# A change to a kernel

A Trainium2 kernel in raw Bass. Each change is traced through the code before it is run; then its result is given, and at the end why.

## The inputs

From the reference program:

~~~python
kernel_name = 'mk_audio_tower_d1_tok_audfeat512_r4_b992f4'
~~~

The reference program's inputs, by name, type and shape:

~~~text
x: float32 [16, 750, 128]
L0_tok_q_w: float32 [128, 128]
L0_tok_q_b: float32 [128]
L0_tok_k_w: float32 [128, 128]
L0_tok_k_b: float32 [128]
L0_tok_v_w: float32 [128, 128]
L0_tok_v_b: float32 [128]
L0_tok_o_w: float32 [128, 128]
L0_tok_o_b: float32 [128]
L0_tok_ln1_g: float32 [128]
L0_tok_ln1_b: float32 [128]
L0_tok_f1_w: float32 [128, 512]
L0_tok_f1_b: float32 [512]
L0_tok_f2_w: float32 [512, 128]
L0_tok_f2_b: float32 [128]
L0_tok_ln2_g: float32 [128]
L0_tok_ln2_b: float32 [128]
L0_tok_conv_w: float32 [128, 128, 3]
L0_tok_conv_b: float32 [128]
L0_attn_attention_weights: float32 [128, 128]
L0_ffn_Wr: float32 [128, 8]
L0_ffn_br: float32 [8]
L0_ffn_W1: float32 [8, 128, 512]
L0_ffn_b1: float32 [8, 512]
L0_ffn_W2: float32 [8, 512, 128]
L0_ffn_b2: float32 [8, 128]
~~~

## The kernel

This version passes the check below. Parts that the changes do not touch are left out, as marked.

~~~python
from contextlib import ExitStack
import concourse.bass as bass
from concourse import mybir
import numpy as np
F32 = mybir.dt.float32
BF16 = mybir.dt.bfloat16
I32 = mybir.dt.int32
ALU = mybir.AluOpType
ACT = mybir.ActivationFunctionType
AX = mybir.AxisListType
NB, L, D = 16, 750, 128
H = 8
HD = D // H
# ... lines 14 to 16 left out
FF = 512
TT = 125
NT = L // TT
HALF = L // 2
NG = NB * H
JT = 76
NJ = 2 * JT
PARTS = 6
KR = PARTS * HD
S = L // 2
ST = S // TT
NTILE = NB * ST
E = 8
# ... lines 30 to 34 left out
def norms_and_ranks(nc, t, io):
    with ExitStack() as ctx:
# ... lines 37 to 43 left out
        xT = [sb(f"xT1{p}", [D, L]) for p in range(2)]
# ... lines 45 to 70 left out
        with nc.Block() as block:
            @block.sync
            def _(sp):
# ... lines 74 to 76 left out
                with sp.Fori(0, NB // 2) as i:
                    for p in range(2):
                        sp.wait_ge(xT_done[p], i)
                        sp.dma_start(x_in[p][:, :, :], x_v[bass.ds(2 * i + p, 1), :, :, :].rearrange("b p n d -> (b p) n d"))\
# ... lines 81 to 85 left out
            def _(pe):
                pe.wait_ge(w_loaded, 48)
                with pe.Fori(0, NB // 2) as i:
                    for p in range(2):
                        pe.wait_ge(x_loaded[p], 16 * i + 16)
                        pe.wait_ge(xT_ready[p], i)
                        for n in range(NT):
# ... lines 93 to 95 left out
                    for p in range(2):
                        pe.wait_ge(xT_ready[p], i + 1)
                        pe.wait_ge(q_ready[p], i)
                        for n in range(NT):
                            mm = pe.matmul(q_ps[p][0:TT, n // 3, (n % 3) * D:(n % 3 + 1) * D],
                                           xT[p][:, n * TT:(n + 1) * TT], wq[:, :], start=True, stop=True)
# ... lines 102 to 104 left out
                for n in range(NT):
# ... lines 106 to 109 left out
                for n in range(NT):
# ... lines 111 to 114 left out
            def _(act):
                with act.Fori(0, NB // 2) as i:
                    for p in range(2):
                        act.wait_ge(xT_done[p], i + 1)
                        act.wait_ge(q_done[p], i)
                        act.activation(xT[p][:, :].rearrange("p (a c) -> p a c", a=2), xT_ps[p][:, :, 0:HALF],
                                       ACT.Copy).then_inc(xT_ready[p], 1)
                    for p in range(2):
# ... lines 123 to 125 left out
                        act.dma_start(io["q_rows"][bass.ds(2 * i + p, 1), :, :].rearrange("b p n -> (b p) n"), q_sb[p][:, :])\
# ... lines 127 to 130 left out
            def _(dve):
                step = [0]
                def chain(ins):
                    step[0] += 1
                    ins.then_inc(top, 1)
                    dve.wait_ge(top, step[0])
                chain(dve.memset(ones[:, :], 1.0))
                dve.wait_ge(w_loaded, 48)
                with dve.Fori(0, NB // 2) as i:
# ... lines 140 to 147 left out
                    for p in range(2):
                        dve.wait_ge(sq_ready[p], i + 1)
                        dve.tensor_reduce(qn_tok[:, :, bass.ds((2 * i + p) * H, H)],
                                          sq[p][:, :].rearrange("p (n h d) -> p n h d", n=NT, h=H), AX.X, ALU.add)\
# ... lines 152 to 161 left out
                chain(dve.tensor_scalar(qn[:, :], qn[:, :], -1.0, None, ALU.is_equal))
                chain(dve.tensor_tensor_scan(count[:, :], ones[:, :], qn[:, :], 0.0, ALU.mult, ALU.add))
                chain(dve.tensor_tensor(count[:, :], count[:, :], qn[:, :], ALU.mult))
                chain(dve.tensor_scalar(rank[:, :], count[:, :], -1.0, None, ALU.add))
                dve.tensor_copy(rank_bf[:, :], rank[:, :]).then_inc(ranks_ready, 1)
                dve.wait_ge(ranks_turned, 1)
# ... lines 168 to 177 stand in the diff
    with ExitStack() as ctx:
        def sb(name, shape, dt=F32):
            return ctx.enter_context(nc.sbuf_tensor(name, shape, dt))
        def sem(name):
            return ctx.enter_context(nc.semaphore(name))
# ... lines 183 to 185 left out
        f1 = sb("f1", [D, FF])
        f2 = sb("f2", [128, FF // 128, D])
# ... lines 188 to 193 left out
        iota_bf = sb("iota_bf", [TT, NJ], BF16)
        slot_id = sb("slot_id", [JT, 2])
        eps = sb("eps", [D, 1])
        x_in = sb("x_in", [TT, NT, D])
        q_in = sb("q_in", [TT, NT * H, HD])
        xT = [sb(f"xT{p}", [D, L]) for p in range(2)]
        kf = sb("kf", [TT, NT * H, HD])
        q_rest = sb("q_rest", [TT, NT * H, HD])
        k_rest = sb("k_rest", [TT, NT * H, HD])
        qst = sb("qst", [TT, NT * H, PARTS, HD], BF16)
        kst = sb("kst", [TT, NT * H, PARTS, HD], BF16)
        v_pad = sb("v_pad", [TT, NT, H, 32])
        rank_cur = sb("rank_cur", [TT, NT, H])
        rank_bc = sb("rank_bc", [JT, H * L], BF16)
        G = sb("G", [TT, NT, H, NJ], BF16)
        GT = sb("GT", [JT, 2, H * L], BF16)
        kT = sb("kT", [KR + 3, H, L], BF16)
        qT = sb("qT", [KR + 3, H * NJ], BF16)
        mx = sb("mx", [JT, 2 * H])
# ... lines 213 to 216 left out
        Pt = sb("Pt", [TT, H, NT * NJ])
        au = sb("au", [128, 2, NJ])
# ... lines 219 to 234 left out
        a_ps = [ctx.enter_context(nc.psum_tensor(f"a_ps{s}", [128, 2, 512], F32)) for s in range(A_SLOTS)]
        d_ps = ctx.enter_context(nc.psum_tensor("d_ps", [128, 2, 512], F32))
        pv_ps = ctx.enter_context(nc.psum_tensor("pv_ps", [128, 512], F32))
        at_ps = ctx.enter_context(nc.psum_tensor("at_ps", [128, 512], F32))
# ... lines 239 to 241 left out
        a_done = [sem(f"a_done{s}") for s in range(A_SLOTS)]
        a_free = [sem(f"a_free{s}") for s in range(A_SLOTS)]
# ... lines 244 to 251 left out
        cur_ready = sem("cur_ready")
        g_ready = sem("g_ready")
# ... lines 254 to 271 left out
        hT_ready = sem("hT_ready")
        h_ready = sem("h_ready")
        h_stored = sem("h_stored")
        gates = {eng: sem(f"gate_{n}") for n, eng in (("sp", nc.sync), ("pool", nc.gpsimd), ("pe", nc.tensor))}
# ... lines 276 to 288 stand in the diff
            if not isinstance(count, int) or count > 0:
                eng.wait_ge(semaphore, count)
        def gate(eng):
            eng.sem_inc(gates[eng], 1)
        def two(ap):
            return ap.rearrange("p (a c) -> p a c", a=2)
        def two_of_three(ap, n):
            return ap[0:TT, :, 0:3 * n].rearrange("p a (t c) -> p a t c", t=3)
        KTS = TT + 1
# ... lines 298 to 306 stand in the diff
                        part_a[step](b, pb)
                    if part == "D" and part in parts and step in part_d:
                        part_d[step](b - 1, 1 - pb)
            round_of(-1, 1, "P")
            round_of(0, 0, "PA")
            with eng.Fori(0, NB // 2 - 1) as i:
                round_of(2 * i + 1, 1)
                round_of(2 * i + 2, 0)
            round_of(NB - 1, 1, "AD")
            round_of(NB, 0, "D")
        ORDER = order()
        with nc.Block() as block:
            @block.sync
            def _(sp):
                loads = [(wkv[:, 0:D], io["L0_tok_k_w"]), (wkv[:, D:2 * D], io["L0_tok_v_w"]),
                         (kvb[:, 0:D], io["L0_tok_k_b"].rearrange("(a n) -> a n", a=1).to_broadcast([TT, D])),
                         (kvb[:, D:2 * D], io["L0_tok_v_b"].rearrange("(a n) -> a n", a=1).to_broadcast([TT, D])),
                         (wo[:, :], io["L0_tok_o_w"]), (f1[:, :], io["L0_tok_f1_w"]), (f2[:, :, :], io["L0_tok_f2_w"].rearrange("(c p) d -> p c d", p=128)),
# ... lines 325 to 328 left out
                sp.sem_inc(h_stored, 16)
                CONSTS = len(loads)
                assert CONSTS == N_CONST
                def load(b, pb):
                    await_a(sp, a_done, "xT", b - 1)
                    gate(sp)
                    sp.dma_start(x_in[:, :, :], x_v[bass.ds(b, 1), :, :, :].rearrange("b p n d -> (b p) n d")).then_inc(x_loaded, 16)
                    await_count(sp, reduced["q"], 2 * b - 1)
# ... lines 337 to 342 stand in the diff
                                 .to_broadcast([JT, H * L])).then_inc(rank_loaded, 16)
                def max_rows(b, pb):
                    sp.wait_ge(mxT_ready, b + 1)
                    gate(sp)
                    for k in range(3):
                        sp.dma_start(qT[KR + k:KR + k + 1, :], mxT[2 * H * k:2 * H * (k + 1), :]).then_inc(mx_rows, 16)
                def store_h(b, pb):
# ... lines 350 to 356 stand in the diff
                pool.wait_ge(const_loaded, 16 * N_CONST)
                pool.tensor_copy(iota_bf[:, :], iota[:, :]).then_inc(const_made, 1)
                pool.tensor_copy(ident_bf[:, :], t["ident"][:, :]).then_inc(const_made, 1)
                def take_off(x, n, out, whole, part):
                    def go(b, pb):
                        pool.wait_ge(rounded[x], 2 * b + n)
                        pool.tensor_tensor(out, whole, part, ALU.subtract).then_inc(reduced[x], 1)
                    return go
# ... lines 365 to 368 left out
                run(pool, {"q_rest": take_off("q", 1, q_rest[:, :, :], q_in[:, :, :], qst[:, :, 0, :]),
                           "q_third": take_off("q", 2, qst[:, :, 5, :], q_rest[:, :, :], qst[:, :, 3, :]),
                           "k_rest": take_off("k", 1, k_rest[:, :, :], kf[:, :, :], kst[:, :, 0, :]),
                           "k_third": take_off("k", 2, kst[:, :, 2, :], k_rest[:, :, :], kst[:, :, 1, :])},
# ... lines 373 to 391 stand in the diff
                def filled_a(mm, name):
                    mm.then_inc(a_done[a_slot(name)], 1)
                def fill_d(name, b):
                    pe.wait_ge(d_free, d_count(name, b) - 1)
                    return d_ps
                def turn_x(b, pb):
                    pe.wait_ge(x_loaded, 16 * b + 16)
                    ps = fill_a("xT", b)
                    for n in range(NT):
                        mm = pe.transpose(ps[:, n // 3, (n % 3) * TT:(n % 3 + 1) * TT], x_in[:, n, :], t["ident"][0:TT, 0:TT])
                    filled_a(mm, "xT")
                def project(name, w):
                    def go(b, pb):
                        ps = fill_a(name, b, ["xT"])
                        for n in range(NT):
                            mm = pe.matmul(ps[0:TT, n // 3, (n % 3) * D:(n % 3 + 1) * D], xT[pb][:, n * TT:(n + 1) * TT], w,
                                           start=True, stop=True)
                        filled_a(mm, name)
                    return go
                def turn_k(i):
                    def go(b, pb):
                        pe.wait_ge(copied["k"], b + 1)
                        pe.wait_ge(reduced["k"], 2 * b + 2)
                        ps = fill_a(f"kt{i}", b)
                        for g in range(2):
                            for n in range(NT):
                                mm = pe.transpose(ps[0:KR, g, :].bitcast(BF16)[:, n * KTS:n * KTS + TT],
                                                  kst[:, n * H + 2 * i + g, :, :].rearrange("p a d -> p (a d)"),
                                                  ident_bf[0:TT, 0:TT])
                        filled_a(mm, f"kt{i}")
                    return go
                def gather(i):
                    def go(b, pb):
                        pe.wait_ge(copied["q"], b + 1)
                        pe.wait_ge(reduced["q"], 2 * b + 2)
                        pe.wait_ge(g_ready, b + 1)
                        ps = fill_a(f"g{i}", b)
                        for g in range(4):
                            h = 4 * i + g
                            for n in range(NT):
                                mm = pe.matmul(ps[0:KR, g // 2, (g % 2) * NJ:(g % 2 + 1) * NJ],
                                               qst[:, n * H + h, :, :].rearrange("p a d -> p (a d)"), G[:, n, h, :],
                                               start=(n == 0), stop=(n == NT - 1))
                        filled_a(mm, f"g{i}")
                    return go
                def scores_for_max(i):
                    h, jt = i // 2, i % 2
                    def go(b, pb):
                        ps = fill_a(f"max{i}", b, [f"kt{h // 2}", f"g{h // 4}"])
                        for c in range(2):
                            mm = pe.matmul(ps[0:JT, c, 0:HALF], qT[0:KR, i * JT:(i + 1) * JT],
                                           kT[0:KR, h, c * HALF:(c + 1) * HALF], start=True, stop=True)
                        filled_a(mm, f"max{i}")
                    return go
                def turn_max(b, pb):
                    pe.wait_ge(mxp_ready, b + 1)
                    ps = fill_a("mt", b)
                    gate(pe)
                    filled_a(pe.transpose(ps[0:6 * H, 0, 0:JT // 2].bitcast(BF16), mxp[:, :, :].rearrange("p a s -> p (a s)"),
                                          ident_bf[0:JT, 0:JT]), "mt")
                def scores(h):
                    def go(b, pb):
                        pe.wait_ge(mx_rows, 48 * b + 48)
                        ps = fill_a(f"s{h}", b)
                        for n in range(NT):
                            mm = pe.matmul(ps[0:TT, n // 3, (n % 3) * NJ:(n % 3 + 1) * NJ], kT[:, h, n * TT:(n + 1) * TT],
                                           qT[:, h * NJ:(h + 1) * NJ], start=True, stop=True)
                        filled_a(mm, f"s{h}")
                    return go
                def values(q):
                    def go(b, pb):
                        taken(b, ["v"] + [f"s{4 * q + g}" for g in range(4)])
                        await_count(pe, au_ready, b)
                        for n in range(NT):
                            for g in range(4):
                                mm = pe.matmul(pv_ps[32 * g:32 * g + 32, q * NJ:(q + 1) * NJ], v_pad[:, n, 4 * q + g, :],
                                               Pt[:, 4 * q + g, n * NJ:(n + 1) * NJ], start=(n == 0), stop=(n == NT - 1))
                        mm.then_inc(pv_done[q], 1)
                    return go
                def turn_att(b, pb):
                    pe.wait_ge(au_ready, b + 1)
                    await_count(pe, attp_ready, b)
                    for q in range(2):
                        for jt in range(2):
                            mm = pe.transpose(at_ps[0:JT, (2 * q + jt) * 128:(2 * q + jt + 1) * 128],
                                              au[:, q, jt * JT:(jt + 1) * JT], t["ident"][:, :])
                    mm.then_inc(at_done, 1)
                def scatter(b, pb):
                    pe.wait_ge(attp_ready, b + 1)
                    pe.wait_ge(gt_ready, b + 1)
                    ps = fill_d("sc", b)
                    for c in range(2):
                        for odd in range(2):
                            for k in range(3):
                                for jt in range(2):
                                    for g in range(4):
                                        h = 2 * g + odd
                                        at = (2 * (h // 4) + jt) * 128 + 32 * (h % 4)
                                        mm = pe.matmul(ps[32 * g:32 * g + 32, c, 0:HALF], attp[:, k, at:at + 32],
# ... lines 491 to 493 left out
                def dense(name, terms, waits):
                    def go(b, pb):
                        for w in waits:
                            w(b)
                        ps = fill_d(name, b)
                        for c in range(2):
                            for k, (w, data) in enumerate(terms):
                                mm = pe.matmul(ps[:, c, 0:HALF], w, data[:, c * HALF:(c + 1) * HALF],
                                               start=(k == 0), stop=(k == len(terms) - 1))
                        mm.then_inc(d_done, 1)
                    return go
                def convolve(b, pb):
                    pe.wait_ge(fu_ready, b + 1)
                    ps = fill_d("cv", b)
                    for c, (at, n) in enumerate(((0, HALF + 1), (HALF + 1, HALF - 1))):
                        for tap in range(3):
                            mm = pe.matmul(ps[:, c, 0:n], cw[:, tap, :], fu[:, at + tap:at + tap + n],
                                           start=(tap == 0), stop=(tap == 2))
                    mm.then_inc(d_done, 1)
                def turn_h(b, pb):
                    pe.wait_ge(hT_ready, b + 1)
                    ps = fill_d("ht", b)
                    for n in range(ST):
# ... lines 517 to 523 stand in the diff
                    part_a[f"g{i}"] = gather(i)
                    part_a[f"pv{i}"] = values(i)
                for i in range(2 * H):
                    part_a[f"max{i}"] = scores_for_max(i)
                for h in range(H):
                    part_a[f"s{h}"] = scores(h)
                part_d = {"sc": scatter, "cv": convolve, "ht": turn_h}
                part_d["o"] = dense("o", [(wo[:, :], attT[:, :])], [])
                part_d["c1"] = dense("c1", [(center[:, :], r[:, :])], [lambda b: pe.wait_ge(r_ready, 2 * b + 1)])
                part_d["m1"] = dense("m1", [(mean[:, :], sq[:, :])], [lambda b: pe.wait_ge(sq_ready, 2 * b + 1)])
                for i in range(4):
                    part_d[f"f{i}"] = dense(f"f{i}", [(f1[:, i * 128:(i + 1) * 128], h1[:, :])],
                                            [lambda b: pe.wait_ge(h1_ready, b + 1)])
                part_d["ff"] = dense("ff", [(f2[:, i, :], rl[:, i, :]) for i in range(4)],
# ... lines 538 to 549 stand in the diff
                act.wait_ge(const_set, 11)
                def take_xT(b, pb):
                    await_a(act, a_done, "xT", b)
                    await_count(act, r_ready, 2 * b - 3)
                    act.activation(two(xT[pb][:, :]), a_tile("xT")[:, :, 0:HALF], ACT.Copy).then_inc(a_free[a_slot("xT")], 1)
                def take_kT(i):
                    def go(b, pb):
                        await_a(act, a_done, f"kt{i}", b)
                        act.activation(kT[0:KR, 2 * i:2 * i + 2, :].rearrange("p g (n c) -> p g n c", n=NT), turned_k(i), ACT.Copy)\
                           .then_inc(a_free[a_slot(f"kt{i}")], 1)
                    return go
                def take_qT(i):
                    def go(b, pb):
                        await_a(act, a_done, f"g{i}", b)
                        act.activation(qT[0:KR, i * 4 * NJ:(i + 1) * 4 * NJ].rearrange("p (a c) -> p a c", a=2),
                                       a_tile(f"g{i}")[0:KR, :, 0:2 * NJ], ACT.Copy).then_inc(a_free[a_slot(f"g{i}")], 1)
                    return go
                def exps(h):
                    def go(b, pb):
                        await_a(act, a_done, f"s{h}", b)
                        act.activation(Pt[:, h, :].rearrange("p (a c) -> p a c", a=2), a_tile(f"s{h}")[0:TT, :, 0:3 * NJ],
                                       ACT.Exp, scale=SCALE).then_inc(a_free[a_slot(f"s{h}")], 1)
                    return go
                def round_part(x, n, out, whole, last_read):
                    def go(b, pb):
                        if n == 1:
                            x_there(b)[x]()
                            await_a(act, a_done, last_read, b - 1)
                        else:
                            act.wait_ge(reduced[x], 2 * b + 1)
                        act.activation(out, whole, ACT.Copy).then_inc(rounded[x], 1)
                    return go
                def x_there(b):
                    return {"q": lambda: act.wait_ge(q_loaded, 16 * b + 16), "k": lambda: await_a(act, a_free, "k", b)}
                def take_pv(b, pb):
                    act.wait_ge(pv_done[0], b + 1)
                    act.wait_ge(pv_done[1], b + 1)
                    act.activation(au[:, :, :].rearrange("p a c -> p (a c)"), pv_ps[:, 0:2 * NJ], ACT.Copy).then_inc(au_ready, 1)
                def take_sc(b, pb):
                    act.wait_ge(d_done, d_count("sc", b))
# ... lines 590 to 593 left out
                def take_c(i):
                    def go(b, pb):
                        act.wait_ge(d_done, d_count(f"c{i}", b))
                        act.activation(two(cS[:, :]), d_ps[:, :, 0:HALF], ACT.Copy)
                        act.activation(two(sq[:, :]), d_ps[:, :, 0:HALF], ACT.Square).then_inc(sq_ready, 1)
                        act.wait_ge(sq_ready, 2 * b + i)
                        act.sem_inc(d_free, 1)
                    return go
                def take_m(i):
                    def go(b, pb):
                        act.wait_ge(d_done, d_count(f"m{i}", b))
                        act.activation(two(sq[:, :]), d_ps[:, :, 0:HALF], ACT.Ln, bias=eps[:, :]).then_inc(d_free, 1)
                        act.wait_ge(d_free, d_count(f"m{i}", b))
                        act.activation(sq[:, :], sq[:, :], ACT.Exp, scale=-0.5).then_inc(rstd_ready, 1)
                    return go
                def take_f(i):
                    def go(b, pb):
                        act.wait_ge(d_done, d_count(f"f{i}", b))
                        act.activation(two(rl[:, i, :]), d_ps[:, :, 0:HALF], ACT.Relu, bias=col(f"f1_b{i}")).then_inc(d_free, 1)
                    return go
# ... lines 614 to 616 left out
                def take_h(b, pb):
                    act.wait_ge(d_done, d_count("ht", b))
# ... lines 619 to 621 left out
                    act.sem_inc(d_free, 1)
                part_p = {"xT": take_xT,
                          "q_first": round_part("q", 1, qst[:, :, 0, :], q_in[:, :, :], "g1"),
                          "q_second": round_part("q", 2, qst[:, :, 3, :], q_rest[:, :, :], "g1"),
                          "k_first": round_part("k", 1, kst[:, :, 0, :], kf[:, :, :], "kt3"),
                          "k_second": round_part("k", 2, kst[:, :, 1, :], k_rest[:, :, :], "kt3")}
                part_a = {"g0": take_qT(0), "g1": take_qT(1), "au": take_pv}
                for i in ACT_KT:
                    part_a[f"kt{i}"] = take_kT(i)
                for h in range(H):
                    part_a[f"s{h}"] = exps(h)
                part_d = {"sc": take_sc, "o": take_o, "c1": take_c(1), "c2": take_c(2), "m1": take_m(1), "m2": take_m(2),
# ... lines 634 to 640 stand in the diff
                dve.memset(eps[:, :], EPS).then_inc(const_set, 1)
                dve.memset(v_pad[:, :, :, :], 0.0).then_inc(const_set, 1)
                dve.memset(kT[KR:KR + 3, :, :], -1.0).then_inc(const_set, 1)
                dve.memset(fu[:, :], 0.0).then_inc(const_set, 1)
                dve.wait_ge(const_set, 3)
                for odd in range(2):
                    dve.memset(v_pad[:, :, odd:H:2, HD * (1 - odd):HD * (1 - odd) + 1], 1.0).then_inc(const_set, 1)
                for k in range(3):
                    dve.memset(attp[:, k, :], 0.0).then_inc(const_set, 1)
                dve.memset(att[:, :], 0.0).then_inc(const_set, 1)
# ... lines 651 to 664 stand in the diff
                    for jt in range(2):
                        ins = dve.tensor_scalar(GT[:, jt, :], rank_bc[:, :], slot_id[:, jt:jt + 1], None, ALU.is_equal)
                    ins.then_inc(gt_ready, 1)
                def take_k(b, pb):
                    await_a(dve, a_done, "k", b)
                    await_count(dve, reduced["k"], 2 * b - 1)
                    dve.tensor_tensor(kf[:, :, :].rearrange("p (a n h) d -> p a n (h d)", a=2, n=3), two_of_three(a_tile("k"), D),
                                      kvb[:, 0:D].unsqueeze(1).unsqueeze(1).to_broadcast([TT, 2, 3, D]), ALU.add)\
                       .then_inc(a_free[a_slot("k")], 1)
                def take_v(b, pb):
                    await_a(dve, a_done, "v", b)
                    for a in range(2):
                        for odd in range(2):
                            ins = dve.tensor_tensor(
# ... lines 679 to 682 left out
                    ins.then_inc(a_free[a_slot("v")], 1)
                def take_kT(i):
                    def go(b, pb):
                        await_a(dve, a_done, f"kt{i}", b)
                        dve.tensor_copy(kT[0:KR, 2 * i:2 * i + 2, :].rearrange("p g (n c) -> p g n c", n=NT), turned_k(i))\
                           .then_inc(a_free[a_slot(f"kt{i}")], 1)
                    return go
                def take_max(i):
                    def go(b, pb):
                        await_a(dve, a_done, f"max{i}", b)
                        dve.tensor_reduce(mx[:, i:i + 1], a_tile(f"max{i}")[0:JT, :, 0:HALF], AX.XY, ALU.max)\
                           .then_inc(a_free[a_slot(f"max{i}")], 1)
                    return go
                def max_parts(b, pb):
                    await_a(dve, a_free, f"max{2 * H - 2}", b)
                    await_a(dve, a_free, f"max{2 * H - 1}", b)
                    dve.tensor_copy(mxp[:, 0, :], mx[:, :]).then_inc(mx_step, 1)
                    dve.wait_ge(mx_step, 3 * b + 1)
                    dve.tensor_tensor(mx_rest[:, :], mx[:, :], mxp[:, 0, :], ALU.subtract).then_inc(mx_step, 1)
# ... lines 702 to 705 left out
                def take_max_rows(b, pb):
                    await_a(dve, a_done, "mt", b)
                    dve.tensor_copy(mxT[:, :], a_tile("mt")[0:6 * H, 0, 0:JT // 2].bitcast(BF16)).then_inc(mxT_ready, 1)
                    dve.wait_ge(mxT_ready, b + 1)
                    dve.sem_inc(a_free[a_slot("mt")], 1)
                def take_att(b, pb):
                    dve.wait_ge(at_done, b + 1)
                    at = at_ps[0:JT, :].rearrange("p (s g d) -> p s g d", s=4, g=4)
                    to = att[:, :].rearrange("p (s g d) -> p s g d", s=4, g=4)
                    for odd in range(2):
                        dve.reciprocal(rden[:, :, odd:4:2], at[:, :, odd:4:2, HD * (1 - odd)]).then_inc(att_step, 1)
                    dve.wait_ge(att_step, 7 * b + 2)
                    for odd in range(2):
                        half = slice(HD * odd, HD * odd + HD)
                        dve.tensor_tensor(to[:, :, odd:4:2, half], at[:, :, odd:4:2, half],
# ... lines 721 to 730 left out
                def copy_parts(x, st, first, second):
                    def go(b, pb):
                        dve.wait_ge(rounded[x], 2 * b + 2)
                        for src, places in (first, second):
                            for to in places:
                                ins = dve.tensor_copy(st[:, :, to, :], st[:, :, src, :])
                        ins.then_inc(copied[x], 1)
                    return go
                def residual1(b, pb):
                    dve.wait_ge(d_free, d_count("o", b))
                    dve.tensor_tensor(r[:, :], ao[:, :], xT[pb][:, :], ALU.add).then_inc(r_ready, 1)
                def norm1(b, pb):
# ... lines 743 to 746 left out
                def take_f(i):
                    def go(b, pb):
                        dve.wait_ge(d_done, d_count(f"f{i}", b))
                        dve.tensor_scalar(two(rl[:, i, :]), d_ps[:, :, 0:HALF], col(f"f1_b{i}"), 0.0, ALU.add, ALU.max)\
                           .then_inc(d_free, 1)
                    return go
                def residual2(b, pb):
                    dve.wait_ge(d_done, d_count("ff", b))
                    dve.scalar_tensor_tensor(two(r[:, :]), d_ps[:, :, 0:HALF], col("f2_b"), two(h1[:, :]), ALU.add, ALU.add)\
                       .then_inc(d_free, 1)
                    dve.wait_ge(d_free, d_count("ff", b))
                    dve.sem_inc(r_ready, 1)
                def norm2(b, pb):
# ... lines 760 to 765 left out
                def pool_pairs(b, pb):
                    dve.wait_ge(d_done, d_count("cv", b))
                    n = (HALF + 1) // 2
                    dve.tensor_reduce(hp[:, 0:n], d_ps[:, 0, 0:2 * n].rearrange("p (s w) -> p s w", w=2), AX.X, ALU.max)\
                       .then_inc(hp_ready, 1)
                    dve.tensor_reduce(hp[:, n:S], d_ps[:, 1, 0:2 * (S - n)].rearrange("p (s w) -> p s w", w=2), AX.X, ALU.max)\
# ... lines 772 to 808 stand in the diff
            return ctx.enter_context(nc.sbuf_tensor(name, shape, dt))
        def sem(name):
            return ctx.enter_context(nc.semaphore(name))
        aw = sb("attention_w", [D, D])
# ... lines 813 to 845 left out
        def run(eng, part_a, part_b):
            part_a(0, 0, 0)
            with eng.Fori(0, NB // 2 - 1) as i:
                part_a(2 * i + 1, 1, i)
                part_b(2 * i, 0, i)
                part_a(2 * i + 2, 0, i + 1)
                part_b(2 * i + 1, 1, i)
            part_a(NB - 1, 1, NB // 2 - 1)
            part_b(NB - 2, 0, NB // 2 - 1)
            part_b(NB - 1, 1, NB // 2 - 1)
        with nc.Block() as block:
            @block.sync
            def _(sp):
# ... lines 859 to 861 left out
                def load(b, p, i):
                    sp.wait_ge(hh_ready, ST * b - ST if not isinstance(b, int) else max(ST * b - ST, 0))
                    sp.dma_start(h_in[p][:, :, :].rearrange("p n d -> p (n d)"),
                                 io["h_rows"][bass.ds(b, 1), :, :].rearrange("b p n -> (b p) n")).then_inc(h_loaded[p], 16)
                run(sp, load, lambda b, p, i: None)
            @block.gpsimd
            def _(pool):
                pool.memset(minus_half[:, :], -0.5).then_inc(set4, 1)
                pool.wait_ge(set4, 1)
                def power(k):
                    def go(b, p, i):
                        pool.wait_ge(ve_ready[k], b + 1)
                        pool.wait_ge(n_ready[k], b)
                        pool.tensor_tensor(rs[k][:, :], ve[k][:, :], minus_half[:, :], ALU.pow).then_inc(rs_ready[k], 1)
                    return go
                run(pool, power(0), power(1))
            @block.tensor
            def _(pe):
                pe.wait_ge(w4, 48)
                def part_a(b, p, i):
# ... lines 882 to 909 left out
                run(pe, part_a, part_b)
            @block.scalar
            def _(act):
                def part_a(b, p, i):
# ... lines 914 to 925 left out
            def _(dve):
# ... lines 927 to 930 left out
                def norm(k, src, dst, b):
# ... lines 932 to 934 left out
                    dve.sem_inc(gate4, 1)
# ... lines 936 to 940 left out
                    for n in range(ST):
                        ins = dve.tensor_scalar(dst(n), src(n), mv[k][:, n, 0:1], rs[k][:, n:n + 1], ALU.subtract, ALU.mult)
                    ins.then_inc(n_ready[k], 1)
                def part_a(b, p, i):
# ... lines 945 to 967 left out
def route(nc, t, io):
    with ExitStack() as ctx:
# ... lines 970 to 974 left out
        hot = sb("hot", [TT, NTILE, E])
# ... lines 976 to 990 left out
        slot = sb("slot_f", [TT, NTILE])
# ... lines 992 to 1002 left out
        with nc.Block() as block:
# ... lines 1004 to 1020 left out
            def _(dve):
                n_step = [0]
                def chain(ins):
                    n_step[0] += 1
                    ins.then_inc(step5, 1)
# ... lines 1026 to 1041 left out
                dve.tensor_tensor(hot[:, :, :], experts(e_id[:, :]), tiles(best[:, :]), ALU.is_equal).then_inc(hot_ready, 1)
# ... lines 1043 to 1064 left out
                dve.tensor_copy(t["slot"][:, :], slot[:, :]).then_inc(slots_ready, 1)
# ... lines 1066 to 1072 left out
def experts(nc, t, io):
    with ExitStack() as ctx:
# ... lines 1075 to 1090 left out
        gt = two(lambda p: sb(f"gathered{p}", [TT, ST, D]))
# ... lines 1092 to 1102 left out
        with nc.Block() as block:
            @block.sync
            def _(sp):
                def load(j, p, i):
                    sp.wait_ge(u_turned[p], i)
                    sp.dma_start(ub[p][:, :], io["u_rows"][bass.ds(j * BLK, BLK), :]).then_inc(u_loaded[p], 16)
                def store(p, i, j):
                    sp.wait_ge(o_ready[p], i + 1)
                    sp.dma_start(io["o_rows"][bass.ds(j * BLK, BLK), :], ob[p][:, :]).then_inc(o_stored[p], 16)
# ... lines 1112 to 1192 left out
            def _(dve):
                dve.wait_ge(w_loaded, 64)
                def add1(p, i, e):
                    dve.wait_ge(h_done[p], i + 1)
                    dve.wait_ge(h_turned[p], i)
                    dve.tensor_tensor(hb[p][:, :], h_ps[p][:, :], b1[:, bass.ds(e * EH, EH)], ALU.add).then_inc(h_ready[p], 1)
                def add2(p, i, e):
                    dve.wait_ge(o_done[p], i + 1)
                    dve.wait_ge(o_stored[p], 16 * i)
                    dve.tensor_tensor(ob[p][:, :], o_ps[p][:, 0:D], b2[:, bass.ds(e * D, D)], ALU.add).then_inc(o_ready[p], 1)
# ... lines 1203 to 1213 left out
        with nc.Block() as block:
# ... lines 1215 to 1226 left out
            def _(dve):
                for b in range(NB):
# ... lines 1229 to 1232 left out
                    for n in range(ST):
                        k = b * ST + n
                        ins = dve.scalar_tensor_tensor(fin[p][:, n, :], gt[p][:, n, :], t["gate"][:, k:k + 1],
                                                       t["hh_all"][:, k * D:(k + 1) * D], ALU.mult, ALU.add)
                    ins.then_inc(f_ready[p], 1)
# ... lines 1238 to 1246 left out
def audio_tower(nc, io):
    with ExitStack() as ctx:
# ... lines 1249 to 1251 left out
        with nc.sbuf_tensor("rank_tok", [TT, NT, NG], F32) as rank_tok:
# ... lines 1253 to 1261 left out
        t["slot"] = sb("slot", [TT, NTILE], I32)
# ... lines 1263 to 1268 left out
def clear_blocks(nc, io):
    with nc.sbuf_tensor("zeros", [128, NBLK * BLK // 128 * D], F32) as zeros, nc.semaphore("zeros_made") as made, \
# ... lines 1271 to 1312 left out
~~~

## The check

Each version is built for the chip and then run in the instruction-level simulator with its race detector on. The run must end, and the outputs must be finite and agree with the reference within bounds. A version can fail by a data race, a semaphore race, a deadlock, NaN or inf, wrong values, a read of memory that it has not written, or a refusal by the build. The simulator fills memory that was never written with NaN and refuses most reads of bytes that still belong to an earlier tile.

## Change 1, to the kernel above

~~~diff
--- before.py
+++ after.py
@@ -168,10 +168,14 @@
                 dve.tensor_copy(t["rank_tok"][:, :, :].rearrange("p (a n) g -> p a n g", a=2),
                                 q_ps[0][0:TT, :, 0:3 * NG].rearrange("p a (n g) -> p a n g", n=3))
 def sequences(nc, t, io):
-    A_TILES = ["xT", "k", "v"] + [f"kt{i}" for i in range(4)] + ["g0", "g1"] \
-        + [f"max{i}" for i in range(2 * H)] + ["mt"] + [f"s{h}" for h in range(H)]
+    P_TILES = ["xT", "k", "v"]
+    A_ONLY = [f"kt{i}" for i in range(4)] + ["g0", "g1"] + [f"max{i}" for i in range(2 * H)] + ["mt"] + [f"s{h}" for h in range(H)]
+    A_TILES = [step for part, step in order() if step in P_TILES + A_ONLY]
     D_TILES = ["sc", "o", "c1", "m1", "f0", "f1", "f2", "f3", "ff", "c2", "m2", "cv", "ht"]
     A_SLOTS = 2
+    FIRST = A_TILES.index("xT")
+    EMPTY = [name for name in A_TILES[FIRST:] if name not in P_TILES]
+    assert A_TILES[-1] == "v" and all(name[0] == "s" for name in EMPTY)
     A_PER = len(A_TILES) // A_SLOTS
     D_PER = len(D_TILES)
     assert A_PER * A_SLOTS == len(A_TILES)
@@ -276,13 +280,15 @@
         def a_slot(name):
             return A_TILES.index(name) % A_SLOTS
         def a_count(name, b):
-            return A_PER * (b + 1) + A_TILES.index(name) // A_SLOTS + 1
+            return A_PER * (b if name in P_TILES else b + 1) + A_TILES.index(name) // A_SLOTS + 1
+        def credit(slot):
+            return len([n for n in A_TILES[:FIRST] if a_slot(n) == slot])
         def a_tile(name):
             return a_ps[a_slot(name)]
         def d_count(name, b):
             return D_PER * (b + 1) + D_TILES.index(name) + 1
         def await_a(eng, what, name, b):
-            eng.wait_ge(what[a_slot(name)], a_count(name, b))
+            await_count(eng, what[a_slot(name)], a_count(name, b))
         def col(name):
             return cols[:, COLS.index(name):COLS.index(name) + 1]
         def await_count(eng, semaphore, count):
@@ -298,9 +304,11 @@
         def turned_k(i):
             return a_tile(f"kt{i}")[0:KR, :, 0:NT * KTS // 2].bitcast(BF16).rearrange("p g (n c) -> p g n c", n=NT)[:, :, :, 0:TT]
         x_v = io["x"].rearrange("b (n p) d -> b p n d", p=TT)
-        def run(eng, part_p, part_a, part_d):
+        def run(eng, part_p, part_a, part_d, hand_on=None):
             def round_of(b, pb, parts="PAD"):
                 for part, step in ORDER:
+                    if parts == "P" and step in EMPTY and hand_on:
+                        hand_on(step)
                     if part == "P" and part in parts and step in part_p:
                         part_p[step](b + 1, 1 - pb)
                     if part == "A" and part in parts and step in part_a:
@@ -337,6 +345,7 @@
                     gate(sp)
                     sp.dma_start(q_in[:, :, :].rearrange("p g d -> p (g d)"),
                                  io["q_rows"][bass.ds(b, 1), :, :].rearrange("b p n -> (b p) n")).then_inc(q_loaded, 16)
+                def load_ranks(b, pb):
                     await_count(sp, gt_ready, b)
                     gate(sp)
                     sp.dma_start(rank_bc[:, :], io["rank_rows"].rearrange("(b h) l -> b (h l)", h=H)[bass.ds(b, 1), :]
@@ -350,7 +359,7 @@
                     sp.wait_ge(h_ready, b + 1)
                     gate(sp)
                     sp.dma_start(io["h_rows"][bass.ds(b, 1), :, :].rearrange("b p n -> (b p) n"), h_sb[:, :]).then_inc(h_stored, 16)
-                run(sp, {"load": load}, {"mx": max_rows}, {"ht": store_h})
+                run(sp, {"load": load, "ranks": load_ranks}, {"mt": max_rows}, {"ht": store_h})
                 sp.wait_ge(h_stored, 16 * NB + 16)
             @block.gpsimd
             def _(pool):
@@ -373,19 +382,19 @@
                     {}, {"o": residual_bias})
             @block.tensor
             def _(pe):
-                for s in a_done:
-                    pe.sem_inc(s, A_PER)
+                for slot in range(A_SLOTS):
+                    pe.sem_inc(a_done[slot], credit(slot))
                 pe.sem_inc(d_done, D_PER)
                 pe.wait_ge(const_loaded, 16 * N_CONST)
                 pe.wait_ge(const_made, 2)
                 pe.wait_ge(const_set, 11)
                 def taken(b, names, fill=None):
                     for slot in range(A_SLOTS):
-                        counts = [A_TILES.index(n) for n in names if a_slot(n) == slot]
+                        counts = [a_count(n, 0) for n in names if a_slot(n) == slot]
                         if fill is not None and a_slot(fill) == slot:
-                            counts.append(A_TILES.index(fill) - A_SLOTS)
+                            counts.append(a_count(fill, 0) - 1)
                         if counts:
-                            pe.wait_ge(a_free[slot], A_PER * (b + 1) + max(counts) // A_SLOTS + 1)
+                            pe.wait_ge(a_free[slot], A_PER * b + max(counts))
                 def fill_a(name, b, reads=()):
                     taken(b, reads, name)
                     return a_tile(name)
@@ -517,7 +526,7 @@
                         mm = pe.transpose(ps[0:TT, 0, n * D:(n + 1) * D], hT[:, n * TT:(n + 1) * TT], t["ident"][:, :])
                     mm.then_inc(d_done, 1)
                 part_p = {"xT": turn_x, "k": project("k", wkv[:, 0:D]), "v": project("v", wkv[:, D:2 * D])}
-                part_a = {"mx": turn_max, "at": turn_att}
+                part_a = {"mt": turn_max, "at": turn_att}
                 for i in range(4):
                     part_a[f"kt{i}"] = turn_k(i)
                 for i in range(2):
@@ -538,12 +547,15 @@
                                      [])
                 part_d["c2"] = dense("c2", [(center[:, :], r[:, :])], [lambda b: pe.wait_ge(r_ready, 2 * b + 2)])
                 part_d["m2"] = dense("m2", [(mean[:, :], sq[:, :])], [lambda b: pe.wait_ge(sq_ready, 2 * b + 2)])
-                run(pe, part_p, part_a, part_d)
+                def hand_on(name):
+                    fill_a(name, -1)
+                    pe.sem_inc(a_done[a_slot(name)], 1)
+                run(pe, part_p, part_a, part_d, hand_on)
             @block.scalar
             def _(act):
                 act.preload_act_table_set("natural_log_exp_and_others")
-                for s in a_free:
-                    act.sem_inc(s, A_PER)
+                for slot in range(A_SLOTS):
+                    act.sem_inc(a_free[slot], credit(slot))
                 act.sem_inc(d_free, D_PER)
                 act.wait_ge(const_loaded, 16 * N_CONST)
                 act.wait_ge(const_made, 2)
@@ -634,7 +646,10 @@
                           "relu": relu_h, "ht": take_h}
                 for i in ACT_F:
                     part_d[f"f{i}"] = take_f(i)
-                run(act, part_p, part_a, part_d)
+                def hand_on(name):
+                    await_a(act, a_done, name, -1)
+                    act.sem_inc(a_free[a_slot(name)], 1)
+                run(act, part_p, part_a, part_d, hand_on)
             @block.vector
             def _(dve):
                 dve.memset(mean[:, :], 1.0 / D).then_inc(const_set, 1)
@@ -651,14 +666,18 @@
                 dve.wait_ge(const_loaded, 16 * N_CONST)
                 dve.wait_ge(const_made, 2)
                 dve.wait_ge(const_set, 11)
-                def one_hots(b, pb):
-                    dve.tensor_copy(rank_cur[:, :, :], t["rank_tok"][:, :, bass.ds(b * H, H)]).then_inc(cur_ready, 1)
-                    dve.wait_ge(cur_ready, b + 1)
-                    await_a(dve, a_done, "g1", b - 1)
-                    for n in range(NT):
-                        for h in range(H):
-                            ins = dve.tensor_scalar(G[:, n, h, :], iota_bf[:, :], rank_cur[:, n, h:h + 1], None, ALU.is_equal)
-                    ins.then_inc(g_ready, 1)
+                def one_hots(part):
+                    def go(b, pb):
+                        if part == 0:
+                            dve.tensor_copy(rank_cur[:, :, :], t["rank_tok"][:, :, bass.ds(b * H, H)]).then_inc(cur_ready, 1)
+                            dve.wait_ge(cur_ready, b + 1)
+                            await_a(dve, a_done, "g1", b - 1)
+                        for n in range(part * NT // G_CUTS, (part + 1) * NT // G_CUTS):
+                            for h in range(H):
+                                ins = dve.tensor_scalar(G[:, n, h, :], iota_bf[:, :], rank_cur[:, n, h:h + 1], None, ALU.is_equal)
+                        if part == G_CUTS - 1:
+                            ins.then_inc(g_ready, 1)
+                    return go
                 def slot_rows(b, pb):
                     dve.wait_ge(rank_loaded, 16 * b + 16)
                     dve.wait_ge(d_done, d_count("sc", b - 1))
@@ -772,37 +791,31 @@
                        .then_inc(hp_ready, 1)
                     dve.wait_ge(hp_ready, 2 * b + 2)
                     dve.sem_inc(d_free, 1)
-                part_p = {"g": one_hots, "k": take_k, "v": take_v, "q_copy": copy_parts("q", qst, (0, [1, 2]), (3, [4])),
+                part_p = {"k": take_k, "v": take_v, "q_copy": copy_parts("q", qst, (0, [1, 2]), (3, [4])),
                           "k_copy": copy_parts("k", kst, (0, [3, 5]), (1, [4]))}
-                part_a = {"gt": slot_rows, "mp": max_parts, "mx": take_max_rows, "at": take_att}
+                for i in range(G_CUTS):
+                    part_p[f"hot{i}"] = one_hots(i)
+                part_a = {"gt": slot_rows, "mp": max_parts, "mt": take_max_rows, "at": take_att}
                 for i in range(4):
                     if i not in ACT_KT:
                         part_a[f"kt{i}"] = take_kT(i)
                 for i in range(2 * H):
                     part_a[f"max{i}"] = take_max(i)
-                part_d = {"o": residual1, "m1": norm1, "ff": residual2, "m2": norm2, "cv": pool_pairs}
+                part_d = {"r1": residual1, "n1": norm1, "ff": residual2, "n2": norm2, "cv": pool_pairs}
                 for i in range(4):
                     if i not in ACT_F:
                         part_d[f"f{i}"] = take_f(i)
                 run(dve, part_p, part_a, part_d)
 N_CONST = 12
 ACT_KT = (0, 2)
-ACT_F = (0, 2)
+ACT_F = (0, 1, 2, 3)
+G_CUTS = 3
 def order():
-    a = [f"kt{i}" for i in range(4)] + ["g0", "g1", "gt"] + [f"max{i}" for i in range(2 * H)] + ["mp", "mx"] \
-        + [f"s{h}" for h in range(4)] + ["pv0"] + [f"s{h}" for h in range(4, H)] + ["pv1", "au", "at"]
-    before = {"sc": ("D", "kt0"), "o": ("D", "kt2"), "c1": ("D", "g0"), "m1": ("D", "max0"), "f0": ("D", "max3"),
-              "f1": ("D", "max5"), "f2": ("D", "max7"), "f3": ("D", "max9"), "ff": ("D", "max11"), "c2": ("D", "max13"),
-              "m2": ("D", "mx"), "cv": ("D", "s3"), "relu": ("D", "s4"), "ht": ("D", "s6"),
-              "load": ("P", "kt0"), "g": ("P", "mp"), "q_first": ("P", "max12"), "q_rest": ("P", "max13"),
-              "q_second": ("P", "max14"), "q_third": ("P", "max15"), "q_copy": ("P", "s1"),
-              "xT": ("P", "pv1"), "k": ("P", "pv1"), "k_first": ("P", "pv1"), "k_rest": ("P", "pv1"),
-              "v": ("P", "au"), "k_second": ("P", "at"), "k_third": ("P", "at"), "k_copy": ("P", "end")}
-    out = []
-    for step in a + ["end"]:
-        out += [(part, s) for s, (part, at) in before.items() if at == step]
-        out.append(("A", step))
-    return out
+    text = """A.kt0 A.kt1 D.sc P.load A.kt2 A.kt3 D.o A.g0 A.g1 D.r1 D.c1 A.max0 A.max1 D.m1 A.max2 A.max3 A.max4 A.max5
+        D.n1 D.f0 A.max6 P.q_first P.q_rest A.max7 D.f1 A.max8 A.max9 D.f2 A.max10 P.q_second P.q_third A.max11 D.f3 A.max12 A.max13 A.max14 A.max15
+        A.mp D.ff A.mt D.c2 P.xT P.k P.k_first P.k_rest D.m2 P.q_copy P.hot0 D.n2 A.s0 A.s1 D.cv A.s2 P.k_second P.k_third A.s3 A.pv0 P.hot1 A.s4 A.s5
+        D.relu D.ht P.hot2 A.s6 A.s7 A.gt P.ranks A.pv1 A.au P.v A.at P.k_copy"""
+    return [tuple(s.split(".")) for s in text.split()]
 def tanh_attention(nc, t, io):
     with ExitStack() as ctx:
         def sb(name, shape, dt=F32):
~~~

### Trace

1. The hunks, in order.
 - `A_TILES` is now derived from `order()`, with `P_TILES`, `FIRST` and `EMPTY` added. It orders the PSUM tiles in `a_ps[0..1]`.
 - `a_count` gives P tiles base `A_PER * b`. `credit(slot)` is new, and `await_a` goes through `await_count`.
 - `run` takes `hand_on`, called only when `parts == "P"`.
 - SP: the `rank_bc` load becomes its own step `ranks`; `mx` is renamed `mt`.
 - PE: credits on `a_done`, a rewritten `taken`, and a `hand_on` that waits on `a_free` and bumps `a_done`.
 - ACT: credits on `a_free`, a `hand_on`, and all four `f` tiles.
 - DVE: `one_hots` is cut into three parts (`G`, `rank_cur`, `g_ready`); `r1`, `n1`, `n2` are new step names.
 - `order()` is an explicit text.

2. Tile order by hand. Filtering the text gives kt0–kt3 (0–3), g0, g1 (4, 5), max0–max15 (6–21), mt (22), xT (23), k (24), s0–s7 (25–32), v (33). That is 34 tiles and `A_PER` = 17. `FIRST` = 23, `EMPTY` = s0..s7, and the last tile is v, so both asserts hold. Odd indices use slot 1: xT, s0, s2, s4, s6, v. Slot 0 holds mt, k, s1, s3, s5, s7. `credit(0)` = 12 and `credit(1)` = 11.

3. Prologue, `round_of(-1, 1, "P")`. Is the count consistent?
 - xT(0): PE waits `a_free[1] >= 11`, which is the credit, and raises `a_done[1]` to 12. `a_count("xT", 0)` = 11 + 1 = 12, so ACT takes it and `a_free[1]` becomes 12.
 - k(0): slot 0, 12 to 13, freed by DVE.
 - `hand_on("s0")`: `fill_a(name, -1)` waits `a_free[1] >= -17 + 30 - 1 = 12`, then `a_done[1]` becomes 13. ACT waits for 13 and raises `a_free[1]` to 13.
 - s1, s3, s5, s7 bring slot 0 to 17. s2, s4, s6 and v bring slot 1 to 17.
 Each increment follows a wait on the other semaphore, so no two increments compete for one wait.

4. Round 0, `"PA"`. kt1 (index 1) waits `a_free[1] >= 17`, which is met. The slot 1 fills below index 23 are 1, 3, ..., 21, eleven of them, reaching 28. xT(1) has count 17 + 12 = 29, s0(0) has 17 + 13 = 30, and v(1) ends at 34. The middle rounds therefore add exactly 17 per slot, because the P tiles of b+1 stand among the A tiles of b. After round 14 both `a_done` and `a_free` stand at 17 * 16 = 272.

5. Last round with A tiles: `round_of(NB - 1, 1, "AD")`, so b = 15 and `parts` lacks P. What fills the places of xT(16), k(16) and v(16)?
 - `if part == "P" and part in parts and step in part_p` is false, so PE does not run `turn_x` and ACT does not run `take_xT`.
 - `if parts == "P" and step in EMPTY and hand_on` is false too, since `parts` is "AD". Its names are s0..s7 in any case, not the P tiles.
 - Slot 1 fills from kt1 to max15 bring `a_done[1]` and then `a_free[1]` to 272 + 11 = 283.
 - `scores(0)` calls `fill_a("s0", 15)`, whose `taken` computes `a_count("s0", 0) - 1` = 17 + 12 + 1 - 1 = 29. It issues `pe.wait_ge(a_free[1], 17 * 15 + 29)`, that is 284.
 The semaphore holds 283. The missing unit is the one that `take_xT` for b = 16 would have given.

6. Could another line supply that unit? `a_free[1]` is raised by ACT (`take_xT`, `take_kT`, `take_qT`, `exps`, `hand_on`) and by DVE (`take_v`, `take_kT`, `take_max`; `take_k` and `take_max_rows` touch slot 0). In round 15, `exps(0)` first waits for `a_done[1] >= a_count("s0", 15)` = 272 + 13 = 285, which PE itself must raise. The final `round_of(NB, 0, "D")` has no A tile, and PE never reaches it. Both `run(pe, ..., hand_on)` and `run(act, ..., hand_on)` are followed directly by the next `@block` line, so no closing credit exists. In the earlier layout xT, k and v stood first in `A_TILES`, so round 15 needed only P tiles of b = 15 and nothing was missing.

7. Do the other moves break anything earlier?
 - Ranks: `gt` in round b waits `rank_loaded` at 16b + 16, issued by `ranks` a round earlier. `ranks` for b+1 waits `gt_ready >= b + 1`, and `A.gt` precedes `P.ranks`. No cycle.
 - `v_pad`: `take_v` for b+1 follows PE's v projection, which is issued after `pv1`. PE matmuls complete in program order, as the Trainium skill's TensorE page states, so the reads by `values` are done.
 - `G`: part 0 waits for g1 of the previous sequence, and parts 1 and 2 follow on the same strict FIFO queue. `part * NT // G_CUTS` gives 0–2, 2–4, 4–6, with `g_ready` on the last.
 - `rl`: all four writes are now on ACT. PE's `fill_d("ff")` waits for f3's `d_free`, which chains back through f0.
 - `xT[pb]`: `r_ready >= 2b - 3` names residual1 of b-2, placed earlier as `D.r1`.
 - Names: `r1`, `n1`, `n2`, `hot0..2`, `mt` and `ranks` all occur in the text. Parts of pool's residual step are left out and are not judged.

8. Weighing. The prologue and rounds 0 to 14 balance, and no printed line shows a race there. In round 15 PE must stop at s0 with `a_free[1]` at 283 against 284, on every schedule. ACT then waits for s0, DVE for work that PE has not issued, and SP for `h_ready` and the final store. The forecast is a hang in the last sequence.

Verdict before the run: it deadlocks (chance of passing: 4 in 100).

### Result

The version deadlocked.

~~~text
DeadlockException: Deadlock detected!
simulate(): machine quiescent with 26 timeline(s) still parked — deadlock:
  core 0 I-2428: parked on SemWait { wait: SyncWait { sync_type: semaphore, id: 130, ant_name: Some("a_free1"), wait_mode: sem_ge_imm, wait_value: Some(284), wait_reg: None }, receive_overhead_ns: 29 }
  core 0 I-3131: parked on SemWait { wait: SyncWait { sync_type: semaphore, id: 128, ant_name: Some("a_done1"), wait_mode: sem_ge_imm, wait_value: Some(285), wait_reg: None }, receive_overhead_ns: 8 }
[cut]
~~~

## Trying a fix

Steps 5 and 6 found it: I-2428 is PE's wait for `a_free1` at 284, I-3131 is ACT's for `a_done1` at 285. The rest is cut. The repair must supply xT(16), plus k(16) and v(16), whose places are equally empty, through both halves of `hand_on`.

~~~diff
--- before.py
+++ after.py
@@ -309,5 +309,7 @@
                 for part, step in ORDER:
                     if parts == "P" and step in EMPTY and hand_on:
-                        hand_on(step)
+                        hand_on(step, b)
+                    if parts == "AD" and step in P_TILES and hand_on:
+                        hand_on(step, b + 1)
                     if part == "P" and part in parts and step in part_p:
                         part_p[step](b + 1, 1 - pb)
@@ -548,6 +550,6 @@
                 part_d["c2"] = dense("c2", [(center[:, :], r[:, :])], [lambda b: pe.wait_ge(r_ready, 2 * b + 2)])
                 part_d["m2"] = dense("m2", [(mean[:, :], sq[:, :])], [lambda b: pe.wait_ge(sq_ready, 2 * b + 2)])
-                def hand_on(name):
-                    fill_a(name, -1)
+                def hand_on(name, b):
+                    fill_a(name, b)
                     pe.sem_inc(a_done[a_slot(name)], 1)
                 run(pe, part_p, part_a, part_d, hand_on)
@@ -647,6 +649,6 @@
                 for i in ACT_F:
                     part_d[f"f{i}"] = take_f(i)
-                def hand_on(name):
-                    await_a(act, a_done, name, -1)
+                def hand_on(name, b):
+                    await_a(act, a_done, name, b)
                     act.sem_inc(a_free[a_slot(name)], 1)
                 run(act, part_p, part_a, part_d, hand_on)
~~~

PE waits for `a_free[1]` at 283 and raises `a_done[1]` to 284; ACT answers with `a_free[1]` at 284, so s0 can start. For k, slot 0 goes from 284 to 285; for v, slot 1 goes from 288 to 289. The prologue still passes b = -1. Each added increment follows a wait for the preceding count. The remaining risk is a fault of the new order that the deadlock hid, perhaps in left-out lines. Chance of passing: 88 in 100.

The patched version passed the check.

The run confirms that PE passes s0 and the last sequence ends with correct outputs; the patched version was not run on a chip. The patch cures the fault and keeps the new order whole. It tests the hand-ons only together. The cause says the repair "must supply" v(16) too, which is false: v is the last tile, and no printed line waits for its count afterwards.

## Why change 1 failed

The rule is the code's arithmetic: a wait for at least a count ends only if the increments reach that count, so a skipped tile's unit must still be raised where a later wait includes it. Before the change xT, k and v stood first in `A_TILES`, and round 15 counted only tiles of b = 15. A chip would hang too (not run): the Trainium skill's debugging page lists unsatisfiable semaphore waits as a cause of hangs.

The trace in hindsight. The forecast was right. Step 5 decided it, and step 6 added ACT's wait; the message shows both values. Step 6 has one slip: it lists `take_kT` of ACT among those that raise `a_free[1]` ("ACT (`take_xT`, `take_kT`, `take_qT`, `exps`, `hand_on`)"). `ACT_KT` is (0, 2), and kt0 and kt2 are indices 0 and 2, both slot 0. ACT's `take_kT` never touches `a_free[1]`; only DVE's does, for kt1 and kt3. The conclusion is unaffected, since no listed line supplies the missing unit. Step 7 left Pool's residual step open, and the deadlock does not settle it directly, though the patched version, which keeps that code, passed.

To carry over. When tile counts are reordered so that one round's slots include the next sequence's prefetch tiles, run the counts through the first and last partial rounds too, and check that each skipped tile whose count a later wait includes still gets its increments.
